# A change to a kernel

A Trainium2 kernel in raw Bass. Each change is traced through the code before it is run; then its result is given, and at the end why.

## The inputs

From the reference program:

~~~python
kernel_name = 'mk_conv_preact_d4_conv_nchw8_r2_9cd7cc'
~~~

The reference program's inputs, by name, type and shape:

~~~text
x: float32 [16, 8, 256, 256]
L1_conv_ln_gamma: float32 [128]
L1_conv_ln_beta: float32 [128]
L1_conv_in_proj_w: float32 [512, 128]
L1_conv_conv_w: float32 [256, 1, 4]
L1_conv_conv_b: float32 [256]
L1_conv_x_proj_w: float32 [72, 256]
L1_conv_dt_proj_w: float32 [256, 8]
L1_conv_dt_proj_b: float32 [256]
L1_conv_A_log: float32 [256, 32]
L1_conv_D: float32 [256]
L1_conv_out_proj_w: float32 [128, 256]
L2_conv_weight: float32 [8, 8, 3, 3]
L2_conv_bias: float32 [8]
L3_conv_weight: float32 [8, 8, 3, 3]
L3_conv_bias: float32 [8]
~~~

## The kernel

This version passes the check below. Parts that the changes do not touch are left out, as marked.

~~~python
from contextlib import ExitStack
import concourse.bass as bass
from concourse import mybir
F32 = mybir.dt.float32
BF16 = mybir.dt.bfloat16
ALU = mybir.AluOpType
ACT = mybir.ActivationFunctionType
P = 128
B, C, H, W = 16, 8, 256, 256
R = 4
TH, TW = H // R, W // R
L = TH * TW
BAND = H // (P // C)
NB = H // BAND
BANDS = BAND // R
T = 512
NC = L // T
TROWS = T // TW
CB = T // W
DI = 256
NH = DI // P
S = 32
DTR = 8
TAPS = 4
PAD = TAPS - 1
XR = 2 * S + DTR
ER = 2 * 3 * C
BORDER = -2.0
# ... lines 29 to 31 left out
C_GROUP, C_RING = 1, 4
# ... lines 33 to 35 left out
POOL_U = [2, 6, 9, 11, 14, 17, 19, 22, 25, 27]
DVE_U = [s for s in range(S) if s not in POOL_U]
ND, NP = len(DVE_U), len(POOL_U)
U_AHEAD = sum(s < U_RING for s in POOL_U)
LAG = 4
GS = 4
# ... lines 42 to 59 left out
PAD_PARTS = 4
PAD_NORM = ("joint", "z1")
PADDED_AT = ((0, 28), (4, 3))
EDGES_AT = ((1, 0), (4, 8))
LOAD_Z = (0, STORE_X2 + 1)
RAW_STATS, Z_STATS = (0, 9), (0, 14)
X1_STATS = [(5, 24 + k) for k in range(NC - 1)] + [(6, 18)]
X1_LOADS = ([(5, BASE + 2 + n) for n in range(4)], [(6, BASE + 1)])
RAW_PIECES = 4
RAW_DMAS = RAW_PIECES + 2
RAW, Z0, Z1, X1 = range(4)
# ... lines 71 to 83 left out
            work.append((0, ("gn_mean", name)))
        if VAR_AT[name] == (c, s):
            work.append((0, ("gn_var", name)))
    return work
# ... lines 88 to 93 stand in the diff
              ("dt", -1, 0), ("dt", -1, 1)]
BODY_USES = [use for c in range(NC) for s in range(S) for part, use in tensor_extras(c, s)
             if part == n_parts(use) - 1]
LAST_USES = ([("out_last", 0), ("gn_mean", "z0_last"), ("gn_var", "z0_last")] + [("conv_last", 0, k) for k in range(NC)]
             + [("gn_mean", "z1_last"), ("gn_var", "z1_last")] + [("conv_last", 1, k) for k in range(NC)])
BY_BANK = [[[use for use in uses if bank_of(use) == bank] for uses in (FIRST_USES, BODY_USES, LAST_USES)]
           for bank in range(2)]
def build(nc, x, scan_w, conv_w, const, out):
    x1_dram = nc.dram_tensor("x1_dram", (C, TH, R, R, TW), F32, kind="Internal").ap()
    x2_dram = nc.dram_tensor("x2_dram", (TH, P, TW), F32, kind="Internal").ap()
    bc_dram = nc.dram_tensor("bc_dram", (2, 2 * S, T), F32, kind="Internal").ap()
    with ExitStack() as ctx:
# ... lines 106 to 109 left out
        def sem(name):
            return ctx.enter_context(nc.semaphore(name))
        center_m = sb("center_m", [P, P])
        mean_m = sb("mean_m", [P, P])
        ident = sb("ident", [P, P])
# ... lines 115 to 127 left out
        a_neg = sb("a_neg", [P, NH * S])
        gamma = sb("gamma", [P, 1])
        beta = sb("beta", [P, 1])
        w_main = [sb(f"w_main{n}", [P, 3, P]) for n in range(2)]
        w_edge = [w_dt[0:ER + 1, n * P:(n + 1) * P] for n in range(2)]
        eps_col = sb("eps_col", [P, 1])
        raw = sb("raw", [P, BAND + 2, W])
        norm = sb("norm", [P, R + 2, W + 2])
        vmax = sb("vmax", [P, R, W + 2])
        x1 = sb("x1", [P, L])
        z = sb("z", [P, L])
        padded = sb("padded", [P, NB + 2, W + 2])
        edge = sb("edge", [2 * S, 2, T])
# ... lines 141 to 149 left out
        halo = sb("halo", [P, 4])
        spare = sb("spare", [P, 1])
# ... lines 152 to 154 left out
        cen = sb("cen", [P, T])
        xz = sb("xz", [P, 2, NH, T])
        rstd, sq = xz[:, 0, 0], xz[:, 0, 1]
# ... lines 158 to 170 left out
        proj_ps = ps("proj_ps", [P, T])
        side_ps = ps("side_ps", [P, T])
# ... lines 173 to 178 left out
        setup_v = sem("setup_v")
        setup_a = sem("setup_a")
        setup_p = sem("setup_p")
        proj_filled = sem("proj_ps_filled")
        proj_emptied = sem("proj_ps_emptied")
        side_filled = sem("side_ps_filled")
        side_emptied = sem("side_ps_emptied")
        raw_in = sem("raw_in")
        dil = sem("dilation_steps")
        x1_rows_out = sem("x1_rows_out")
        x1_in = sem("x1_patch_in")
# ... lines 190 to 196 left out
        padded_done = sem("padded_done")
        edge_in = [sem(f"edge_rows_in{k}") for k in range(2)]
        stored = sem("stored")
# ... lines 200 to 217 left out
        b_in = [sem(f"b_row_in{r}") for r in range(B_RING)]
        a_made = sem("decay")
        h_done = sem("h_done")
        kept = sem("carry_kept")
# ... lines 222 to 228 stand in the diff
                return first.index(use) + 1
            if use in last:
                return len(first) + B * len(body) + last.index(use) + 1
            return b * len(body) + len(first) + body.index(use) + 1
        def read(b, *use):
            return used(b, *use) + 1
# ... lines 235 to 244 left out
        def start_ahead(engine, *semaphores, n=1):
            for semaphore in semaphores:
                engine.sem_inc(semaphore, AHEAD * n)
# ... lines 248 to 257 left out
        def behind(c, s, n):
            at = c * S + s - n
# ... lines 260 to 263 left out
        def last_user(c, s, ring):
            n = c * S + s
            at = n - 1
# ... lines 267 to 272 left out
        def a_free(b, c, s, half):
            n = (c * S + s) * NH + half
            slot, at = a_slot(c * S + s, half), n - 1
            while a_slot(at % UNITS // NH, at % NH) != slot:
                at -= 1
            return b * UNITS + at + 1 + AHEAD * NH
# ... lines 279 to 290 stand in the diff
                sp.dma_start(dst, src).then_inc(weights_in, 16)
            load(center_m[:, :], const["center"])
            load(mean_m[:, :], const["mean"])
            load(ident[:, :], const["ident"])
# ... lines 295 to 299 left out
            for half in range(NH):
                rows = slice(half * P, (half + 1) * P)
# ... lines 302 to 312 left out
            for n in range(2):
                load(sq[:, 72 * n:72 * (n + 1)], conv_w[f"main{n}"])
            sp.wait_ge(edge_zero, 2)
            for n in range(2):
                with nc.allow_non_contiguous_dma(reason="a few weights, once"):
                    load(w_edge[n][0:ER // 2, 0:C * R:R], conv_w[f"above{n}"])
                    load(w_edge[n][ER // 2:ER, P - C * R + R - 1:P:R], conv_w[f"below{n}"])
# ... lines 320 to 336 stand in the diff
                rows = slice((NC - 1) * TROWS, TH) if part else slice(0, (NC - 1) * TROWS)
                for ch in channels:
                    sp.dma_start(x1[ch * R * R:(ch + 1) * R * R, :].rearrange("p (t w) -> p t w", w=TW)[:, rows],
                                 x1_dram[ch].rearrange("t r q w -> (r q) t w")[:, rows]).then_inc(x1_in, 16)
            def move_parts(b, c):
                sp.wait_ge(proj_emptied, read(b, "xproj", c))
# ... lines 343 to 349 left out
            def load_c(b, c, k):
                if k >= C_RING:
                    sp.wait_ge(hc_done, state(b, c, (k - C_RING) * C_GROUP + C_GROUP - 1))
                first = S + k % GROUPS * C_GROUP
                rows = bc_dram[(c + k // GROUPS) % 2, first:first + C_GROUP, :]
                sp.dma_start(c_sb[:, k % C_RING], rows.partition_broadcast(P)).then_inc(c_in[k % C_RING], 16)
            def load_b(b, j):
                if j >= B_RING:
                    sp.wait_ge(pu_made, made_by_pool(b, j - B_RING))
                row = POOL_U[j % NP]
                sp.dma_start(b_sb[:, j % B_RING, :],
                             bc_dram[j // NP % 2, row:row + 1, :].partition_broadcast(P)).then_inc(b_in[j % B_RING], 16)
            def store_x2(b, use):
                c = use[1]
                sp.wait_ge(side_emptied, read(b, *use))
                if c == 1:
                    sp.wait_ge(z_in, b * (BANDS * 16) + BANDS * 16)
                at = (c - 1) % NC
                sp.dma_start(x2_dram[at * TROWS:(at + 1) * TROWS].rearrange("t p w -> p t w"),
                             x2[:, (c + 1) % 2].rearrange("p (t w) -> p t w", w=TW)).then_inc(x2_out, 16)
            def load_z(b, k):
                if k == 0:
                    sp.wait_ge(x2_out, chunk(b, 0, 16) + 16)
                sp.dma_start(z[k * C * R:(k + 1) * C * R, :].rearrange("p (g w) -> p g w", g=NB),
                             z_source(k)).then_inc(z_in, 16)
# ... lines 375 to 384 stand in the diff
                    sp.dma_start(edge[(3 + dw) * C:(4 + dw) * C, k % 2, :].rearrange("p (g w) -> p g w", w=W),
# ... lines 386 to 407 stand in the diff
                load_c(0, 0, k)
            for j in range(B_RING + U_AHEAD):
                load_b(0, j)
            sp.sem_inc(stored, BAND * 16)
            with sp.Fori(0, B) as b:
                image_ahead, image_behind = sp.snap((b + 1) % B), sp.snap((b + (B - 1)) % B)
                for c in range(NC):
                    for s in range(S):
                        if (c, s) == (0, 0):
                            sp.wait_ge(stored, b * (BAND * 16) + BAND * 16)
# ... lines 418 to 433 left out
                        for part, places in enumerate(X1_LOADS):
                            if (c, s) == places[0]:
                                sp.wait_ge(base_done, chunk(b, NC - 2 + part))
                            if (c, s) in places:
                                n, at = C // len(places), places.index((c, s))
# ... lines 439 to 448 left out
                        if 0 <= k < BANDS:
                            store_output(b, image_behind, k)
            sp.wait_ge(stored, (B + 1) * BAND * 16)
            store_x2(B, ("out_last", 0))
            for k in range(BANDS):
                load_z(B, k)
# ... lines 455 to 463 stand in the diff
                sp.wait_ge(b_in[j % B_RING], b_loads(B, j))
        @block.gpsimd
# ... lines 466 to 472 stand in the diff
            for nothing in (zs[:, 1], x2[:, 1, :], hc[:, :, :, :]):
                pool.memset(nothing, 0.0).then_inc(setup_p, 1)
            def scale_tokens(b, c):
                pool.wait_ge(rstd_done, chunk(b, c + 1))
                pool.tensor_tensor(cen[:, :], cen[:, :], rstd[:, :], ALU.mult).then_inc(scaled, 1)
            def softplus_sum(b, c, half):
                pool.wait_ge(ln_done, chunk(b, c + 1))
                pool.tensor_tensor(dt[:, (c + 1) % 2, half], xz[:, 0, half], xz[:, 1, half],
                                   ALU.add).then_inc(dt_done, 1)
            def dt_times_x(b, c, half):
                pool.wait_ge(dt_done, chunk(b, c + 1, NH) - (NH - 1 - half))
                pool.wait_ge(silu_done, chunk(b, c + 1))
                at = (c + 1) % 2
                pool.tensor_tensor(dtx[:, at, half], dt[:, at, half], xc[:, half], ALU.mult).then_inc(dtx_done, 1)
# ... lines 487 to 496 stand in the diff
                    pool.wait_ge(dtx_done, chunk(b, c, NH))
                pool.wait_ge(b_in[j % B_RING], b_loads(b, j))
                if c or s >= U_RING:
                    pool.wait_ge(h_done, state(b, *behind(c, s, U_RING), NH))
                pool.tensor_tensor(u_in[:, s % U_RING], dtx[:, c % 2],
# ... lines 502 to 508 stand in the diff
            for half in range(NH):
                dt_times_x(0, -1, half)
            start_ahead(pool, hc_done, pu_made)
# ... lines 512 to 514 left out
            with pool.Fori(0, B) as b:
                for c in range(NC):
                    for s in range(S):
# ... lines 518 to 522 left out
                        pool.tensor_tensor(hc[:, ring_at(c * S + s, HC_RING)], h[:, ring_at(c * S + s, H_RING)],
                                           c_sb[:, s // C_GROUP % C_RING, s % C_GROUP:s % C_GROUP + 1, :].broadcast_to([P, NH, T]),
                                           ALU.mult).then_inc(hc_done, 1)
# ... lines 526 to 531 left out
                                dt_times_x(b, c, half)
                        if (s + U_RING) % S in POOL_U:
                            make_u(b, *behind(c, s, -U_RING))
                        if 1 <= c <= BANDS and s == ADD_DILATED:
# ... lines 536 to 541 stand in the diff
            act.wait_ge(select_in, 16)
            for k, s in enumerate(DVE_U):
                made = act.activation(select[:, k * P:(k + 1) * P], x1[0:3 * S, s * P:(s + 1) * P], ACT.Copy)
            made.then_inc(setup_a, 1)
            act.wait_ge(setup_v, 1)
            def group_deviation(b, name):
                lo, hi = NORMS[name]
                at = norm_number(b, name) * GS
                act.wait_ge(side_filled, used(b, "gn_mean", name))
                act.activation(g_mean[:, lo:hi], side_ps[:, 0:hi - lo], ACT.Copy, scale=-1.0).then_inc(side_emptied, 1)
                act.wait_ge(side_emptied, read(b, "gn_mean", name))
# ... lines 553 to 555 left out
                act.wait_ge(gs, at + 2)
# ... lines 557 to 559 left out
            def group_rstd(b, name):
                lo, hi = NORMS[name]
                act.wait_ge(side_filled, used(b, "gn_var", name))
                act.activation(g_log[:, lo:hi], side_ps[:, 0:hi - lo], ACT.Ln, bias=eps_col[:, :]).then_inc(side_emptied, 1)
                act.wait_ge(side_emptied, read(b, "gn_var", name))
# ... lines 565 to 572 left out
            def halo_scales(number):
                for side in range(2):
                    keep, fill = halo_keep[:, 2 * side:2 * side + 1], halo_keep[:, 2 * side + 1:2 * side + 2]
                    act.activation(halo[:, 2 * side:2 * side + 1], keep, ACT.Identity,
                                   scale=g_rstd[:, RAW:RAW + 1]).then_inc(dil, 1)
                    act.activation(halo[:, 2 * side + 1:2 * side + 2], keep, ACT.Identity, bias=fill,
                                   scale=g_shift[:, RAW:RAW + 1]).then_inc(dil, 1)
# ... lines 580 to 589 left out
            def layer_norm(b, c):
# ... lines 591 to 596 left out
                act.activation(u_ln[:, PAD:], cen[:, :], ACT.Identity, bias=beta[:, :],
                               scale=gamma[:, :]).then_inc(u_done, 1)
            def copy_x(b, c, half):
                act.wait_ge(proj_filled, used(b, "x", c, half))
                act.activation(xz[:, 0, half], proj_ps[:, :], ACT.Identity,
                               bias=conv_bias[:, half:half + 1]).then_inc(proj_emptied, 1)
# ... lines 603 to 618 left out
            def softplus_in(b, c, half):
                act.wait_ge(proj_filled, used(b, "dt", c, half))
                act.activation(xz[:, 0, half], proj_ps[:, :], ACT.Abs, bias=dt_bias[:, half:half + 1])
                act.activation(xz[:, 1, half], proj_ps[:, :], ACT.Relu,
                               bias=dt_bias[:, half:half + 1]).then_inc(proj_emptied, 1)
            def softplus_log(b, c):
                act.wait_ge(proj_emptied, read(b, "dt", c, NH - 1))
                act.activation(xz[:, 0], xz[:, 0], ACT.Exp, scale=-1.0).then_inc(exp_done, 1)
                act.wait_ge(exp_done, chunk(b, c + 1))
                act.activation(xz[:, 0], xz[:, 0], ACT.Ln, bias=1.0).then_inc(ln_done, 1)
            def make_decay(b, c, s):
                if s == 0:
                    act.wait_ge(dt_done, chunk(b, c, NH))
                for half in range(NH):
                    act.wait_ge(h_done, a_free(b, c, s, half))
                    at = half * S + s
                    act.activation(a_ps[:, a_slot(c * S + s, half)], dt[:, c % 2, half], ACT.Exp,
                                   scale=a_neg[:, at:at + 1]).then_inc(a_made, 1)
            def keep(b, c, s):
                act.wait_ge(h_done, state(b, c, s, NH))
                act.activation(carry[:, :, s:s + 1], h[:, ring_at(c * S + s, H_RING), :, T - 1:T], ACT.Copy).then_inc(kept, 1)
            def normed(kind, dst, src):
                return act.activation(dst, src, ACT.Identity, bias=g_shift[:, kind:kind + 1],
                                      scale=g_rstd[:, kind:kind + 1])
            def normalise_band(number, k):
                act.wait_ge(dil, number * DIL + 4 + 6 * k + (k > 0))
                first, last = (1 if k == 0 else 0), (R + 1 if k == BANDS - 1 else R + 2)
                normed(RAW, norm[:, first:last, 1:W + 1], raw[:, k * R + first:k * R + last, :]).then_inc(dil, 1)
                if k in (0, BANDS - 1):
                    side, row = (0, 0) if k == 0 else (1, R + 1)
# ... lines 649 to 667 stand in the diff
                act.activation(x2[:, at % 2], x1[:, at * T:(at + 1) * T], ACT.Identity, bias=g_shift[:, X1:X1 + 1],
                               scale=base_scale[:, :]).then_inc(base_done, 1)
            def make_g1(b, c):
                at = (c + 2) % NC
                act.wait_ge(proj_filled, used(b, "center", c))
                normed(X1, g1[:, :], x1[:, at * T:(at + 1) * T]).then_inc(g1_done, 1)
            def pad(b, n, part):
                rows = NB // PAD_PARTS
                first = part * rows
                normed(Z0 + n, padded[:, 1 + first:1 + first + rows, 1:W + 1].rearrange("p g (w q) -> p g q w", q=R),
                       z[:, first * W:(first + rows) * W].rearrange("p (g q w) -> p g q w", g=rows, q=R)
                       ).then_inc(padded_done, 1)
            group_deviation(0, "raw_first")
# ... lines 681 to 689 stand in the diff
            token_rstd(0, -1)
            layer_norm(0, -1)
            for half in range(NH):
                copy_x(0, -1, half)
# ... lines 694 to 703 left out
            with act.Fori(0, B) as b:
                make_decay(b, 0, 0)
                for c in range(NC):
                    for s in range(S):
# ... lines 708 to 739 left out
                        for n in range(2):
                            part = c * S + s - PADDED_AT[n][0] * S - PADDED_AT[n][1]
# ... lines 742 to 754 left out
            residual(B, ("out_last", 0))
            for n, name in enumerate(("z0_last", "z1_last")):
                group_deviation(B, name)
                group_rstd(B, name)
                for part in range(PAD_PARTS):
# ... lines 760 to 769 stand in the diff
                pe.wait_ge(proj_emptied if bank_of(use) == 0 else side_emptied, used(b, *use))
            def group_product(b, name, rhs):
                lo, hi = NORMS[name]
                for n in range(lo, hi):
                    mm = pe.matmul(side_ps[:, n - lo:n - lo + 1], (group_z if n in (Z0, Z1) else group_m)[:, :],
                                   rhs(n), start=True, stop=True, skip_group_check=True)
                mm.then_inc(side_filled, 1)
# ... lines 777 to 784 left out
            def center(b, c):
                pe.wait_ge(g1_done, chunk(b, c + 1))
                take_scratch(b, "center", c)
                pe.matmul(proj_ps[:, :], center_m[:, :], g1[:, :], start=True, stop=True).then_inc(proj_filled, 1)
            def variance(b, c):
                take_scratch(b, "var", c)
                pe.matmul(proj_ps[:, :], mean_m[:, :], sq[:, :], start=True, stop=True).then_inc(proj_filled, 1)
# ... lines 792 to 811 left out
            def dt_proj(b, c, half):
                pe.wait_ge(hi_done, chunk(b, c + 1))
                take_scratch(b, "dt", c, half)
                pe.matmul(proj_ps[:, :], w_dt[2 * S:XR, half * P:(half + 1) * P], dt_rows[2 * S:XR, :],
                          start=True, stop=True).then_inc(proj_filled, 1)
            def out_proj(b, use, half):
# ... lines 818 to 824 left out
                else:
                    pe.matmul(side_ps[:, :], ident[:, :], x2[:, (c + 1) % 2],
                              start=False, stop=True, skip_group_check=True).then_inc(side_filled, 1)
            def sum_states(b, c, s):
                pe.wait_ge(hc_done, state(b, c, s))
                if s == 0:
                    pe.wait_ge(gated, chunk(b, c))
                    for half in range(NH):
                        pe.matmul(y_ps[:, half], d_diag[:, half, :], xc[:, half],
                                  start=True, stop=False, skip_group_check=True)
                for half in range(NH):
                    mm = pe.matmul(y_ps[:, half], ident[:, :], hc[:, ring_at((c * S + s) % (NC * S), HC_RING), half],
# ... lines 837 to 857 stand in the diff
                    convolve(b, use, part)
                elif name in ("out", "out_last"):
                    out_proj(b, use, part)
                elif name == "x":
                    project_x(b, *at, part)
                elif name == "xproj":
                    x_proj(b, *at, part)
                else:
                    {"center": center, "var": variance, "z": project_z, "dt": dt_proj,
                     "gn_mean": group_mean, "gn_var": group_var}[name](b, *at)
            for half in range(NH):
# ... lines 869 to 874 stand in the diff
            with pe.Fori(0, B) as b:
                for c in range(NC):
                    pe.wait_ge(parts_in, chunk(b, c, 3 * 16))
                    for s in range(S):
# ... lines 879 to 892 left out
        def _(dve):
            steps = 0
            def own(ins):
                nonlocal steps
                steps += 1
                ins.then_inc(setup_v, 1)
# ... lines 899 to 924 stand in the diff
                return partition_stats(RAW, k, raw[:, 1 + 2 * k:3 + 2 * k, :].rearrange("p a w -> p (a w)"))
            def z_stats(kind, k):
                return partition_stats(kind, k, z[:, k * T:(k + 1) * T])
            def x1_stats(k):
                return partition_stats(X1, k, x1[:, k * T:(k + 1) * T])
            def group_local(b, name):
                lo, hi = NORMS[name]
                dve.wait_ge(st, norm_number(b, name) + 1)
                dve.memset(spare[:, :], 0.0)
                for n in range(lo, hi):
                    last = dve.bn_aggr(mv[:, n, :], stats[:, n, :, :])
                last.then_inc(gs, 1)
            def dilate(number, k, step):
# ... lines 938 to 957 stand in the diff
            def make_u(b, c, s):
                if s == DVE_U[0]:
                    dve.wait_ge(dtx_done, chunk(b, c, NH))
                dve.wait_ge(b_cast, made_by_vector(b, c, s))
                if c or s >= U_RING:
                    dve.wait_ge(h_done, state(b, *behind(c, s, U_RING), NH))
                dve.tensor_tensor(u_in[:, s % U_RING], dtx[:, c % 2],
                                  b_ps[:, :].unsqueeze(1).broadcast_to([P, NH, T]), ALU.mult).then_inc(u_made, 1)
            def scan(b, c, s, half):
# ... lines 967 to 978 left out
                dve.tensor_tensor_scan(h[:, r, half], a_ps[:, a_slot(c * S + s, half)], u_in[:, s % U_RING, half], start,
                                       ALU.mult, ALU.add).then_inc(h_done, 1)
            def split_rest(b, c):
                dve.wait_ge(hi_done, chunk(b, c + 1))
                dve.tensor_tensor(proj_ps[0:S, :], proj_ps[0:S, :], parts[:, 0, :], ALU.subtract).then_inc(rest_done, 1)
            def split_lo(b, c):
                dve.wait_ge(mid_done, chunk(b, c + 1))
                dve.tensor_tensor(parts[:, 2, :], proj_ps[0:S, :], parts[:, 1, :], ALU.subtract).then_inc(proj_emptied, 1)
            def gate(b, c):
                dve.wait_ge(summed, state(b, *behind(c, 0, 1)))
                dve.tensor_tensor(zs[:, (c + 1) % 2], y_ps[:, :, :], zs[:, (c + 1) % 2],
                                  ALU.mult).then_inc(gated, 1)
            dve.wait_ge(raw_in, RAW_DMAS * 16)
            for k in range(NC):
                last = raw_stats(k)
            last.then_inc(st, 1)
            dve.sem_inc(proj_emptied, 1)
            dve.sem_inc(side_emptied, 1)
# ... lines 997 to 1004 stand in the diff
            group_local(0, "x1_first")
            split_rest(0, -1)
            split_lo(0, -1)
            start_ahead(dve, u_made)
            start_ahead(dve, h_done, n=NH)
            with dve.Fori(0, B) as b:
                if 0 in DVE_U:
                    make_u(b, 0, 0)
                for c in range(NC):
                    for s in range(S):
# ... lines 1015 to 1024 left out
                        if c == RAW_STATS[0] and 0 <= s - RAW_STATS[1] < NC:
                            if s == RAW_STATS[1]:
                                dve.wait_ge(raw_in, (b + 2) * RAW_DMAS * 16)
                            raw_stats(s - RAW_STATS[1])
                        if c == Z_STATS[0] and 0 <= s - Z_STATS[1] < NC:
                            if s == Z_STATS[1]:
                                dve.wait_ge(z_in, (b + 1) * BANDS * 16)
                            last = z_stats(Z0, s - Z_STATS[1])
                            if s - Z_STATS[1] == NC - 1:
                                last.then_inc(st, 1)
                                group_local(b, "joint")
# ... lines 1036 to 1042 stand in the diff
                                group_local(b, "x1")
                        if 1 <= c <= BANDS and s in DIL_SLOTS[1:]:
                            dilate(b + 1, c - 1, DIL_SLOTS.index(s))
                        for (n, k), states in CONV_AT.items():
# ... lines 1047 to 1051 left out
            dve.wait_ge(z_in, (B + 1) * BANDS * 16)
            for k in range(NC):
                last = z_stats(Z0, k)
            last.then_inc(st, 1)
# ... lines 1056 to 1060 left out
def tables():
# ... lines 1062 to 1068 left out
    halo = np.stack([top, BORDER * (1 - top), bottom, BORDER * (1 - bottom)], axis=1)
    row = np.arange(P) // (C * R) * R + np.arange(P) % R
# ... lines 1071 to 1076 left out
def kernel(x, L1_conv_ln_gamma, L1_conv_ln_beta, L1_conv_in_proj_w, L1_conv_conv_w, L1_conv_conv_b,
# ... lines 1078 to 1094 left out
    for n, (w, bias) in enumerate(((L2_conv_weight, L2_conv_bias), (L3_conv_weight, L3_conv_bias))):
# ... lines 1096 to 1100 left out
        convs[f"bias{n}"] = np.tile(np.repeat(np.asarray(bias), R), BANDS).reshape(1, P)
    nc = bacc.Bacc("TRN2", target_bir_lowering=False, num_devices=1)
    arrays = {}
    def give(name, a):
        a = np.ascontiguousarray(a)
        arrays[name] = a
        return nc.dram_tensor(name, a.shape, mybir.dt.from_np(a.dtype), kind="ExternalInput").ap()
# ... lines 1108 to 1114 left out
~~~

## The check

Each version is built for the chip and then run in the instruction-level simulator with its race detector on. The run must end, and the outputs must be finite and agree with the reference within bounds. A version can fail by a data race, a semaphore race, a deadlock, NaN or inf, wrong values, a read of memory that it has not written, or a refusal by the build. The simulator fills memory that was never written with NaN and refuses most reads of bytes that still belong to an earlier tile.

## Change 1, to the kernel above

~~~diff
--- before.py
+++ after.py
@@ -88,6 +88,8 @@
 def n_parts(use):
     return {"x": TAPS, "conv": 4, "conv_last": 4, "out": NH + 1, "out_last": NH + 1, "xproj": NH}.get(use[0], 1)
 def bank_of(use):
+    if use[0] == "conv_last":
+        return 1 - use[2] % 2
     return 0 if use[0] in ("center", "var", "x", "z", "xproj", "dt") else 1
 FIRST_USES = [("gn_mean", "raw_first"), ("gn_var", "raw_first"), ("gn_mean", "x1_first"), ("gn_var", "x1_first"),
               ("center", -1), ("var", -1), ("x", -1, 0), ("x", -1, 1), ("z", -1, 0), ("z", -1, 1), ("xproj", -1),
@@ -222,7 +224,14 @@
         hc_done = sem("hc_done")
         summed = sem("y_summed")
         gated = sem("y_gated")
+        banks = ((proj_ps, proj_filled, proj_emptied), (side_ps, side_filled, side_emptied))
+        first_norm = sem("first_bands_normed")
+        first_max = sem("first_bands_maxima")
+        first_sum = sem("first_bands_summed")
         block = ctx.enter_context(nc.Block())
+        in_h = h[:, :, :, :].rearrange("p a b t -> p (a b t)")
+        norms = (norm[:, :, :], in_h[:, 0:(R + 2) * (W + 2)].rearrange("p (r w) -> p r w", w=W + 2))
+        vmaxs = (vmax[:, :, :], in_h[:, (R + 2) * (W + 2):(2 * R + 2) * (W + 2)].rearrange("p (r w) -> p r w", w=W + 2))
         def used(b, *use):
             first, body, last = BY_BANK[bank_of(use)]
             if use in first:
@@ -279,12 +288,32 @@
         def c_loads(b, c, k):
             return ((b * NC + c) * GROUPS + k) // C_RING * 16 + 16
         N_WEIGHTS = 33
-        X1_DMAS = 2 * C
+        X1_DMAS, X1_FIRST = 2 * C, BANDS * C
         UNITS, GROUPS = NC * S * NH, S // C_GROUP
-        SETUP_V = 4 + NH + TAPS + 2 * (9 + 6)
-        SETUP_P = 7
+        SETUP_V = 5 + NH + TAPS + 2 * (9 + 6)
+        SETUP_P = 8
+        FIRST_NORM = [2, 3, 4, 6]
         DIL_AT = [4 + 6 * (k + 1) + 1 + (k == BANDS - 1) for k in range(BANDS)]
         DIL = DIL_AT[-1]
+        def image_rows(image):
+            return x[bass.ds(image, 1)].rearrange("o c (g r) w -> (o c g) (r w)", r=BAND)
+        def load_raw_rows(engine, image, piece):
+            rows = BAND // RAW_PIECES
+            engine.dma_start(raw[:, 1 + piece * rows:1 + (piece + 1) * rows, :],
+                             image_rows(image)[:, piece * rows * W:(piece + 1) * rows * W]).then_inc(raw_in, 16)
+        def load_raw_halo(engine, image):
+            img = image_rows(image)
+            engine.dma_start(raw[1:P, 0:1, :], img[0:P - 1, (BAND - 1) * W:]).then_inc(raw_in, 16)
+            engine.dma_start(raw[0:P - 1, BAND + 1:, :], img[1:P, 0:W]).then_inc(raw_in, 16)
+        def load_first_x1(engine, k, channels):
+            engine.wait_ge(x1_rows_out, k * 16 + 16)
+            for ch in channels:
+                engine.dma_start(x1[ch * R * R:(ch + 1) * R * R, :].rearrange("p (g l w) -> p g l w", l=BANDS, w=TW)[:, :, k],
+                                 x1_dram[ch].rearrange("(g l) r q w -> l (r q) g w", l=BANDS)[k]).then_inc(x1_in, 16)
+        def store_rows(engine, image, r, first, last):
+            rows = raw[r // R * C * R + r % R:(r // R + 1) * C * R:R, 1 + first:1 + last, :]
+            dst = out[bass.ds(image, 1)].rearrange("o c (g r) w -> r (o c) g w", r=BAND)[r]
+            engine.dma_start(dst[:, first:last], rows).then_inc(stored, 16)
         @block.sync
         def _(sp):
             def load(dst, src):
@@ -320,17 +349,16 @@
                 load(w_edge[n][ER:ER + 1, :], conv_w[f"bias{n}"])
             sp.dma_start(x1[0:3 * S, :], const["select"]).then_inc(select_in, 16)
             def load_raw(image, piece):
-                img = x[bass.ds(image, 1)].rearrange("o c (g r) w -> (o c g) (r w)", r=BAND)
-                rows = BAND // RAW_PIECES
-                sp.dma_start(raw[:, 1 + piece * rows:1 + (piece + 1) * rows, :],
-                             img[:, piece * rows * W:(piece + 1) * rows * W]).then_inc(raw_in, 16)
+                load_raw_rows(sp, image, piece)
                 if piece == 0:
-                    sp.dma_start(raw[1:P, 0:1, :], img[0:P - 1, (BAND - 1) * W:]).then_inc(raw_in, 16)
-                    sp.dma_start(raw[0:P - 1, BAND + 1:, :], img[1:P, 0:W]).then_inc(raw_in, 16)
+                    load_raw_halo(sp, image)
             def store_x1_rows(number, k):
-                sp.wait_ge(dil, number * DIL + DIL_AT[k])
+                if number is None:
+                    sp.wait_ge(first_sum, k + 1)
+                else:
+                    sp.wait_ge(dil, number * DIL + DIL_AT[k])
                 sp.dma_start(x1_dram.rearrange("c (g l) r q w -> l (c g) r (q w)", l=BANDS)[k],
-                             vmax[:, :, 0:W]).then_inc(x1_rows_out, 16)
+                             (vmaxs[k % 2] if number is None else vmax)[:, :, 0:W]).then_inc(x1_rows_out, 16)
             def load_x1(number, part, channels):
                 if channels[0] == 0:
                     sp.wait_ge(x1_rows_out, number * (BANDS * 16) + BANDS * 16)
@@ -375,10 +403,12 @@
             def z_source(k):
                 return x2_dram.rearrange("t p w -> t (p w)").rearrange("(g l) (m v) -> l m g v", l=BANDS, v=W)[k]
             def load_edge(b, n, k, conv="conv"):
-                if k < 2:
+                if k >= 2:
+                    sp.wait_ge(banks[bank_of((conv, n, k - 2))][1], used(b, conv, n, k - 2))
+                if conv == "conv_last":
+                    sp.wait_ge(padded_done, (b * 2 + n) * PAD_PARTS + min(PAD_PARTS, (2 * k + 2) * PAD_PARTS // NB + 1))
+                elif k < 2:
                     sp.wait_ge(padded_done, (b * 2 + n) * PAD_PARTS + PAD_PARTS)
-                else:
-                    sp.wait_ge(side_filled, used(b, conv, n, k - 2))
                 for dw in range(3):
                     sp.dma_start(edge[dw * C:(dw + 1) * C, k % 2, :].rearrange("p (g w) -> p g w", w=W),
                                  padded[P - C * R + R - 1:P:R, CB * k:CB * (k + 1), dw:dw + W]).then_inc(edge_in[k % 2], 16)
@@ -386,22 +416,19 @@
                                  padded[0:C * R:R, CB * k + 2:CB * (k + 1) + 2, dw:dw + W]).then_inc(edge_in[k % 2], 16)
             def store_output(b, image, k, conv="conv"):
                 sp.wait_ge(side_emptied, read(b, conv, 1, NC - 1))
-                for r in range(R):
-                    rows = raw[k * C * R + r:(k + 1) * C * R:R, 1:BAND + 1, :]
-                    sp.dma_start(out_rows(image, k * R + r), rows).then_inc(stored, 16)
-            def out_rows(image, r):
-                return out[bass.ds(image, 1)].rearrange("o c (g r) w -> r (o c) g w", r=BAND)[r]
+                for r in range(k * R, (k + 1) * R):
+                    store_rows(sp, image, r, 0, BAND)
+            load_raw_rows(sp, 0, RAW_PIECES - 1)
             sp.wait_ge(setup_p, SETUP_P)
-            sp.wait_ge(setup_v, SETUP_V)
+            load_raw_halo(sp, 0)
             sp.dma_start(x2_dram.rearrange("t p w -> p t w"),
                          z[:, :].rearrange("p (t w) -> p t w", w=TW)).then_inc(x2_out, 16)
-            for piece in range(RAW_PIECES):
-                load_raw(0, piece)
+            sp.wait_ge(setup_a, 2)
             for k in range(BANDS):
-                store_x1_rows(0, k)
-            sp.wait_ge(setup_a, 2)
-            for part in range(2):
-                load_x1(0, part, range(C))
+                store_x1_rows(None, k)
+                if k:
+                    load_first_x1(sp, k - 1, range(C // 2))
+            load_first_x1(sp, BANDS - 1, range(C // 2))
             store_c(0, -1)
             move_parts(0, -1)
             for k in range(C_RING):
@@ -455,9 +482,12 @@
             for n in range(2):
                 for k in range(NC):
                     load_edge(B, n, k, "conv_last")
-            for k in range(BANDS):
-                store_output(B, B - 1, k, "conv_last")
-            sp.wait_ge(stored, (B + 2) * BAND * 16)
+            for n_done, first, last in ((NC - 2, 0, BAND - 2 * CB), (NC, BAND - 2 * CB, BAND)):
+                for k in range(n_done - 2, n_done):
+                    sp.wait_ge(banks[bank_of(("conv_last", 1, k))][2], read(B, "conv_last", 1, k))
+                for r in range(BAND if first == 0 else BAND // 2):
+                    store_rows(sp, B - 1, r, first, last)
+            sp.wait_ge(stored, (B + 1) * BAND * 16 + 2 * BAND * 16)
             for r in range(C_RING):
                 sp.wait_ge(c_in[r], c_loads(B, 0, r))
             for j in range(U_AHEAD, U_AHEAD + B_RING):
@@ -466,7 +496,8 @@
         def _(pool):
             pool.memset(w_edge[0][:, :], 0.0).then_inc(edge_zero, 1)
             pool.memset(w_edge[1][:, :], 0.0).then_inc(edge_zero, 1)
-            pool.memset(raw[:, :, :], 0.0).then_inc(setup_p, 1)
+            pool.memset(raw[:, 0:1, :], 0.0).then_inc(setup_p, 1)
+            pool.memset(raw[:, BAND + 1:, :], 0.0).then_inc(setup_p, 1)
             pool.memset(padded[:, :, :], 0.0).then_inc(setup_p, 1)
             pool.memset(edge[:, :, :], 1.0).then_inc(setup_p, 1)
             pool.memset(z[:, :], 0.0).then_inc(setup_p, 1)
@@ -487,10 +518,12 @@
             def add_dilated(number, k):
                 last = number * DIL + DIL_AT[k]
                 pool.wait_ge(dil, last - 1)
-                pool.tensor_tensor(vmax[:, :, 0:W].rearrange("p r (q w) -> p r q w", q=R),
-                                   norm[:, 1:R + 1, 1:W + 1].rearrange("p r (w q) -> p r q w", q=R),
-                                   raw[:, k * R + 1:(k + 1) * R + 1, :].rearrange("p r (w q) -> p r q w", q=R),
-                                   ALU.add).then_inc(dil, 1)
+                add_band(norm, vmax, k).then_inc(dil, 1)
+            def add_band(norm, vmax, k):
+                return pool.tensor_tensor(vmax[:, :, 0:W].rearrange("p r (q w) -> p r q w", q=R),
+                                          norm[:, 1:R + 1, 1:W + 1].rearrange("p r (w q) -> p r q w", q=R),
+                                          raw[:, k * R + 1:(k + 1) * R + 1, :].rearrange("p r (w q) -> p r q w", q=R),
+                                          ALU.add)
             def make_u(b, c, s):
                 j = pool_index(c, s)
                 if s == POOL_U[0]:
@@ -502,7 +535,10 @@
                                    b_sb[:, j % B_RING:j % B_RING + 1, :].broadcast_to([P, NH, T]),
                                    ALU.mult).then_inc(pu_made, 1)
             for k in range(BANDS):
-                add_dilated(0, k)
+                pool.wait_ge(first_max, 4 * k + 4)
+                add_band(norms[k % 2], vmaxs[k % 2], k).then_inc(first_sum, 1)
+            pool.wait_ge(first_sum, BANDS)
+            pool.sem_inc(dil, DIL - 4)
             scale_tokens(0, -1)
             for half in range(NH):
                 softplus_sum(0, -1, half)
@@ -536,6 +572,8 @@
                             add_dilated(b + 1, c - 1)
         @block.scalar
         def _(act):
+            for piece in range(RAW_PIECES - 1):
+                load_raw_rows(act, 0, piece)
             act.preload_act_table_set(LOG_EXP)
             act.wait_ge(weights_in, N_WEIGHTS * 16)
             act.activation(a_neg[:, :], a_neg[:, :], ACT.Exp).then_inc(setup_a, 1)
@@ -649,19 +687,34 @@
                     act.activation(norm[:, row:row + 1, 1:W + 1], raw[:, k * R + row:k * R + row + 1, :], ACT.Identity,
                                    bias=halo[:, 2 * side + 1:2 * side + 2],
                                    scale=halo[:, 2 * side:2 * side + 1]).then_inc(dil, 1)
+            def normalise_first(k):
+                if k == 0:
+                    act.wait_ge(dil, 4)
+                act.wait_ge(setup_v, 3 + NH + TAPS)
+                if k >= 2:
+                    act.wait_ge(first_sum, k - 1)
+                first, last = (1 if k == 0 else 0), (R + 1 if k == BANDS - 1 else R + 2)
+                normed(RAW, norms[k % 2][:, first:last, 1:W + 1],
+                       raw[:, k * R + first:k * R + last, :]).then_inc(first_norm, 1)
+                if k in (0, BANDS - 1):
+                    side, row = (0, 0) if k == 0 else (1, R + 1)
+                    act.activation(norms[k % 2][:, row:row + 1, 1:W + 1], raw[:, k * R + row:k * R + row + 1, :],
+                                   ACT.Identity, bias=halo[:, 2 * side + 1:2 * side + 2],
+                                   scale=halo[:, 2 * side:2 * side + 1]).then_inc(first_norm, 1)
             def residual(b, use):
                 c = use[1]
                 act.wait_ge(side_filled, used(b, *use))
                 act.activation(x2[:, (c + 1) % 2], side_ps[:, :], ACT.Copy).then_inc(side_emptied, 1)
             def copy_conv(b, use):
                 _, n, k = use
-                act.wait_ge(side_filled, used(b, *use))
+                bank, filled, emptied = banks[bank_of(use)]
+                act.wait_ge(filled, used(b, *use))
                 if use == ("conv", 1, 0):
                     act.wait_ge(dil, (b + 1) * DIL + DIL)
                 block_z = z[:, k * T:(k + 1) * T].rearrange("p (g q w) -> p g q w", g=CB, q=R)
                 block_o = raw[:, 1 + CB * k:1 + CB * (k + 1), :].rearrange("p g (w q) -> p g q w", q=R)
-                act.activation(block_o if n else block_z, side_ps[:, :].rearrange("p (g w q) -> p g q w", g=CB, q=R),
-                               ACT.Copy).then_inc(side_emptied, 1)
+                act.activation(block_o if n else block_z, bank[:, :].rearrange("p (g w q) -> p g q w", g=CB, q=R),
+                               ACT.Copy).then_inc(emptied, 1)
             def make_base(b, c):
                 act.wait_ge(x2_out, chunk(b, c, 16) + 16)
                 at = (c + 1) % NC
@@ -681,9 +734,12 @@
             group_rstd(0, "raw_first")
             halo_scales(0)
             for k in range(BANDS):
-                normalise_band(0, k)
+                normalise_first(k)
+            for k in range(BANDS):
+                load_first_x1(act, k, range(C // 2, C))
             group_deviation(0, "x1_first")
             group_rstd(0, "x1_first")
+            act.wait_ge(setup_v, SETUP_V)
             make_base(0, -1)
             normed(X1, g1[:, :], x1[:, 0:T]).then_inc(g1_done, 1)
             centered(0, -1)
@@ -760,10 +816,13 @@
                     pad(B, n, part)
                 for k in range(NC):
                     copy_conv(B, ("conv_last", n, k))
+            for k in range(NC - 2, NC):
+                act.wait_ge(banks[bank_of(("conv_last", 1, k))][2], read(B, "conv_last", 1, k))
+            for r in range(BAND // 2, BAND):
+                store_rows(act, B - 1, r, BAND - 2 * CB, BAND)
         @block.tensor
         def _(pe):
             pe.wait_ge(weights_in, N_WEIGHTS * 16)
-            pe.wait_ge(setup_v, SETUP_V)
             pe.wait_ge(setup_a, 2)
             pe.wait_ge(setup_p, SETUP_P)
             def take_scratch(b, *use):
@@ -837,21 +896,22 @@
                                    start=False, stop=(s == S - 1), skip_group_check=True)
                 mm.then_inc(summed, 1)
             def convolve(b, use, part):
-                _, n, k = use
+                name, n, k = use
+                bank, filled, _ = banks[bank_of(use)]
                 if part == 0:
-                    pe.wait_ge(padded_done, (b * 2 + n) * PAD_PARTS + PAD_PARTS)
+                    pe.wait_ge(padded_done, (b * 2 + n) * PAD_PARTS + (PAD_PARTS if name == "conv" else k // 2 + 1))
                     take_scratch(b, *use)
                 if part < 3:
-                    pe.matmul(side_ps[:, :].rearrange("p (g w) -> p g w", w=W), w_main[n][:, part, :],
+                    pe.matmul(bank[:, :].rearrange("p (g w) -> p g w", w=W), w_main[n][:, part, :],
                               padded[:, 1 + CB * k:1 + CB * (k + 1), part:part + W],
                               start=(part == 0), stop=False, skip_group_check=True)
                 else:
-                    pe.matmul(side_ps[:, :].rearrange("p (g w q) -> p g w q", g=CB, q=R), ident[:, :],
+                    pe.matmul(bank[:, :].rearrange("p (g w q) -> p g w q", g=CB, q=R), ident[:, :],
                               z[:, k * T:(k + 1) * T].rearrange("p (g q w) -> p g w q", g=CB, q=R),
                               start=False, stop=False, skip_group_check=True)
                     pe.wait_ge(edge_in[k % 2], b * (NC * 6 * 16) + ((n * NC + k) // 2 + 1) * (6 * 16))
-                    pe.matmul(side_ps[:, :], w_edge[n][:, :], edge[0:ER + 1, k % 2, :],
-                              start=False, stop=True, skip_group_check=True).then_inc(side_filled, 1)
+                    pe.matmul(bank[:, :], w_edge[n][:, :], edge[0:ER + 1, k % 2, :],
+                              start=False, stop=True, skip_group_check=True).then_inc(filled, 1)
             def extra(b, part, use):
                 name, *at = use
                 if name in ("conv", "conv_last"):
@@ -869,6 +929,8 @@
                 mm = pe.matmul(y_ps[:, half], ident[:, :], hc[:, 0, half], start=True, stop=False,
                                skip_group_check=True)
             for use in FIRST_USES:
+                if use[0] == "center":
+                    pe.wait_ge(setup_v, SETUP_V)
                 for part in range(n_parts(use)):
                     extra(0, part, use)
             start_ahead(pe, b_cast)
@@ -899,26 +961,30 @@
                 dve.wait_ge(setup_v, steps)
             own(dve.memset(eps_col[:, :], EPS))
             dve.wait_ge(weights_in, N_WEIGHTS * 16)
-            dve.wait_ge(setup_a, 1)
-            own(dve.tensor_scalar(a_neg[:, :], a_neg[:, :], -1.0, None, ALU.mult))
             for k in reversed(range(TAPS)):
                 own(dve.tensor_tensor(w_x[:, k, :], w_x[:, 0, :], norm[:, k, 0:DI], ALU.mult))
             for half in range(NH):
                 own(dve.tensor_scalar(d_diag[:, half, :], ident[:, :], d_skip[:, half:half + 1], None, ALU.mult))
-            own(dve.memset(norm[:, :, :], BORDER))
-            own(dve.memset(spare[:, :], 0.0))
             for n in range(2):
-                for dw in range(3):
-                    for kh in range(3):
-                        j = 72 * n + C * (3 * kh + dw)
-                        w = sq[:, j:j + C].unsqueeze(1).unsqueeze(3)
-                        at = sq[:, 144 + 16 * kh:144 + 16 * (kh + 1)].rearrange("p (l r) -> p l r", r=R).unsqueeze(2)
-                        dst = cen[:, 0:P] if kh else w_main[n][:, dw, :]
-                        own(dve.tensor_tensor(dst.rearrange("p (l c r) -> p l c r", l=BANDS, c=C),
-                                              w.broadcast_to([P, BANDS, C, R]), at.broadcast_to([P, BANDS, C, R]),
-                                              ALU.mult))
-                        if kh:
-                            own(dve.tensor_tensor(w_main[n][:, dw, :], w_main[n][:, dw, :], cen[:, 0:P], ALU.add))
+                own(dve.memset(norms[n], BORDER))
+            def prepare_weights():
+                own(dve.memset(spare[:, :], 0.0))
+                dve.wait_ge(setup_a, 1)
+                own(dve.tensor_scalar(a_neg[:, :], a_neg[:, :], -1.0, None, ALU.mult))
+                convolution_weights()
+            def convolution_weights():
+                for n in range(2):
+                    for dw in range(3):
+                        for kh in range(3):
+                            j = 72 * n + C * (3 * kh + dw)
+                            w = sq[:, j:j + C].unsqueeze(1).unsqueeze(3)
+                            at = sq[:, 144 + 16 * kh:144 + 16 * (kh + 1)].rearrange("p (l r) -> p l r", r=R).unsqueeze(2)
+                            dst = cen[:, 0:P] if kh else w_main[n][:, dw, :]
+                            own(dve.tensor_tensor(dst.rearrange("p (l c r) -> p l c r", l=BANDS, c=C),
+                                                  w.broadcast_to([P, BANDS, C, R]), at.broadcast_to([P, BANDS, C, R]),
+                                                  ALU.mult))
+                            if kh:
+                                own(dve.tensor_tensor(w_main[n][:, dw, :], w_main[n][:, dw, :], cen[:, 0:P], ALU.add))
             def partition_stats(kind, k, src):
                 return dve.bn_stats(stats[:, kind, k, :], src)
             def raw_stats(k):
@@ -938,20 +1004,28 @@
                 at = 4 + 6 * k + (k > 0) + (k in (0, BANDS - 1)) + step + 1
                 dve.wait_ge(dil, number * DIL + at - 1)
                 row = R // 2 * ((step - 1) % 2)
+                if k and step == 1:
+                    dve.wait_ge(x1_rows_out, number * (BANDS * 16) + k * 16)
+                max_of_3(norm[:, :, :], vmax[:, :, :], row, step).then_inc(dil, 1)
+            def max_of_3(norm, vmax, row, step):
                 wide, tall = norm[:, row:row + R // 2, :], vmax[:, row:row + R // 2, 0:W]
                 if step <= 2:
-                    if k and step == 1:
-                        dve.wait_ge(x1_rows_out, number * (BANDS * 16) + k * 16)
                     rows_of_3 = bass.AP(wide.tensor, wide.offset, [*wide.ap, (W + 2, 3)])
-                    ins = dve.tensor_reduce(vmax[:, row:row + R // 2, :], rows_of_3, mybir.AxisListType.X, ALU.max)
-                else:
-                    columns_of_3 = bass.AP(tall.tensor, tall.offset, [*tall.ap, (1, 3)])
-                    ins = dve.tensor_reduce(norm[:, 1 + row:1 + row + R // 2, 1:W + 1], columns_of_3,
-                                            mybir.AxisListType.X, ALU.max)
-                ins.then_inc(dil, 1)
+                    return dve.tensor_reduce(vmax[:, row:row + R // 2, :], rows_of_3, mybir.AxisListType.X, ALU.max)
+                columns_of_3 = bass.AP(tall.tensor, tall.offset, [*tall.ap, (1, 3)])
+                return dve.tensor_reduce(norm[:, 1 + row:1 + row + R // 2, 1:W + 1], columns_of_3,
+                                         mybir.AxisListType.X, ALU.max)
+            def dilate_first(k, step):
+                if step == 1:
+                    dve.wait_ge(first_norm, FIRST_NORM[k])
+                    if k >= 2:
+                        dve.wait_ge(x1_rows_out, (k - 1) * 16)
+                dve.wait_ge(first_max, 4 * k + step - 1)
+                row = R // 2 * ((step - 1) % 2)
+                max_of_3(norms[k % 2], vmaxs[k % 2], row, step).then_inc(first_max, 1)
             def conv_stats(b, use):
                 k = use[2]
-                dve.wait_ge(side_emptied, read(b, *use))
+                dve.wait_ge(banks[bank_of(use)][2], read(b, *use))
                 last = z_stats(Z1, k)
                 if k == NC - 1:
                     last.then_inc(st, 1)
@@ -997,8 +1071,9 @@
             group_local(0, "raw_first")
             for k in range(BANDS):
                 for step in range(1, 5):
-                    dilate(0, k, step)
-            dve.wait_ge(x1_in, X1_DMAS * 16)
+                    dilate_first(k, step)
+            prepare_weights()
+            dve.wait_ge(x1_in, X1_FIRST * 16)
             for k in range(NC):
                 last = x1_stats(k)
             last.then_inc(st, 1)
@@ -1036,7 +1111,7 @@
                         if (c, s) in X1_STATS:
                             k = X1_STATS.index((c, s))
                             if k in (0, NC - 1):
-                                dve.wait_ge(x1_in, (b + 1) * X1_DMAS * 16 + (k // (NC - 1) + 1) * C * 16)
+                                dve.wait_ge(x1_in, X1_FIRST * 16 + b * (X1_DMAS * 16) + (k // (NC - 1) + 1) * C * 16)
                             last = x1_stats(k)
                             if k == NC - 1:
                                 last.then_inc(st, 1)
~~~

### Trace

1. The diff, hunk by hunk.
   - `bank_of` sends `conv_last` to bank `1 - k % 2`.
   - New `banks`, `first_norm`, `first_max` and `first_sum`. `norms` and `vmaxs` get second copies inside `h`.
   - Constants: SETUP_V 5+, SETUP_P 8, X1_FIRST = BANDS*C, FIRST_NORM.
   - Helpers: `load_raw_rows`, `load_raw_halo`, `load_first_x1` and `store_rows`, usable from SP and ACT.
   - SP: `load_raw`, `store_x1_rows(None, k)`, `load_edge` and the prologue order change, and so do the final stores.
   - Pool: the raw memset is split into two halo rows. `add_band` is added, with `sem_inc(dil, DIL - 4)`.
   - ACT: first raw loads, `normalise_first`, half of the first x1 loads, `copy_conv` by bank, half of the last stores.
   - PE: the `setup_v` wait moves to "center", and `convolve` works by bank.
   - DVE: weight preparation comes after the first dilation. `dilate_first` is added, `conv_stats` goes by bank, and the x1_in thresholds change.

2. Setup counts. DVE increments setup_v for eps_col (1), TAPS, NH and two norm memsets, which gives 3+NH+TAPS. This is exactly the wait in `normalise_first`. Then come spare, a_neg and 30 weight steps, 5+NH+TAPS+30 in all, equal to SETUP_V. Pool increments setup_p for two raw rows, padded, edge, z and three in the loop, so 8. Both agree.

3. Does the raw load collide with a memset? Rows 1..16 are loaded by DMA, while Pool now clears only rows 0 and 17. The halo DMAs overlap those rows and follow `sp.wait_ge(setup_p, SETUP_P)`. There are 4 pieces plus 2 halos, the six that `dve.wait_ge(raw_in, RAW_DMAS * 16)` asks for. That wait needs the full total, so it does not matter which queue lands first.

4. Second buffers in `h`. The norm copy takes 6*258 = 1548 fp32 and the vmax copy 1032, ending at 2580. Each h slot holds NH*T = 1024 fp32, so three slots are needed. H_RING is in lines left out. Both memsets of `norms` precede ACT's writes through setup_v. The band steps run on 0,1,0,1; each reuse at k=2,3 has ACT wait `first_sum >= k-1`, so Pool has finished reading norms[k%2]. The first scan comes after `dve.wait_ge(x1_in, X1_FIRST * 16)`, which in turn follows every row store out of vmaxs. The reuse of h is ordered.

5. dil. ACT raises it to 4. Pool adds 26 after first_sum is 4, and DIL is 4+24+1+1 = 30. Could Pool's addition satisfy ACT's `wait_ge(dil, 4)`? It needs first_sum, which needs `normalise_first(0)`, which follows that wait, so no. Image 1 continues at 34 as before.

6. x1_rows_out. In the old prologue, `dilate(0, k, 1)` waited for x1_rows_out >= k*16 before writing vmax, and store k waited for that dilation. Only one row store was ever in flight.
   Now SP does, for k=0: wait first_sum 1, issue store 0 from vmaxs[0]. For k=1: wait first_sum 2, issue store 1 from vmaxs[1], and only then `load_first_x1(sp, 0, ...)` with `engine.wait_ge(x1_rows_out, 16)`.
   Does anything make store 1 wait for store 0 to land? SP's line is `sp.wait_ge(first_sum, k + 1)`. First_sum 2 comes from Pool after first_max 8. In `dilate_first` the x1_rows_out wait applies only at `k >= 2`, and ACT's normalise_first(1) has none. So store 0 and store 1 may both be in flight.

7. What can satisfy the value 16? Both stores increment x1_rows_out by 16, as up to sixteen engine completions each. The Trainium skill's DMA page states that completion is not FIFO per issuing engine, and that two in-flight DMAs on one semaphore can fill each other's counts. Ten increments from store 0 and six from store 1 give 16 while parts of band 0 are not in x1_dram. SP then reads `x1_dram[...][0]`.

8. The same at the other waits. DVE at k=2 waits `x1_rows_out >= 16` before overwriting vmaxs[0], which store 0 reads. Store 1 may be in flight there, since its own trigger, first_sum 2, does not depend on DVE k=2. At k=2 on SP, store 2 is issued before the wait for 32. Store 2 needs DVE's band 2, which waited for only 16, so stores 1 and 2 overlap. At k=3, 32 has the same trouble with store 2. ACT's `load_first_x1(act, k, ...)` waits at 16, 32, 48 are exposed likewise. Only 64 is the full total. The suspicion stands.

9. x1_in. The first total is 4 bands * 4 channels from SP plus 4 * 4 from ACT, 32 DMAs, which equals BANDS*C = 32. The later wait starts from X1_FIRST*16 and adds b*16 DMAs plus 8 or 16. The sums agree. The select constants in x1 are read before setup_a 2, which SP waits for; ACT is itself the reader.

10. PE. The early gn matmuls need no setup_v product in the printed lines. "center" now waits for SETUP_V, ahead of w_x, w_main and d_diag uses. No cycle appears: DVE's `prepare_weights` waits for only setup_a 1, and ACT waits SETUP_V after group_rstd of x1_first, whose statistics DVE issues after preparation.

11. conv_last padded counts. `convolve` k reads g = 2k and 2k+1, part k//2, and waits for k//2+1. `load_edge` k reads up to g = 2k+2: k=1 gives 4*4//16+1 = 2, k=6 gives 4, k=7 is capped at 4. All are covered.

12. conv_last banks. Even k uses side_ps and odd k proj_ps; filled, emptied and BY_BANK all go through `bank_of`. Edge slot k%2 is freed through the bank of k-2, the same parity. This closes.

13. Final stores. Rows 0..11 need blocks 0..5, and the wait on k=4 and k=5 covers both banks. Rows 12..15 wait for k=6 and 7. DMAs number 16+8 on SP and 8 on ACT, 32 = 2*BAND, matching the last wait, which is a full total.

14. Weighing. Arithmetic, bank routing and buffer reuse hold in the printed lines, with H_RING unseen. The certain flaw is x1_rows_out: from band 1 on, two row stores on one semaphore are outstanding while 16, 32 and 48 are waited for. The forecast is that the race detector reports a semaphore race in the prologue, ahead of any wrong value.

Verdict before the run: it fails with a semaphore race (chance of passing: 14 in 100).

### Result

The version failed with a semaphore race.

~~~text
SemaphoreRace: SP (I-96) increments semaphore 112:x1_rows_out from 16 to 32 and is not ordered after DVE (I-14791)'s wait for it >= 16, which can be met by SP (I-94) (incremented it to 16) and also by this update: on hardware the wait may pass after either.
~~~

## Trying a fix

Steps 6 to 8 found this: SP I-94 and I-96 are row stores 0 and 1, and DVE I-14791 is the `k >= 2` wait for 16. Store k must start after store k-1 landed; one SP wait orders the increments for the DVE, SP and ACT waits alike.

~~~diff
--- before.py
+++ after.py
@@ -356,4 +356,6 @@
                 if number is None:
                     sp.wait_ge(first_sum, k + 1)
+                    if k:
+                        sp.wait_ge(x1_rows_out, k * 16)
                 else:
                     sp.wait_ge(dil, number * DIL + DIL_AT[k])
~~~

Store k now starts only after `x1_rows_out` has reached k * 16, so its increment follows all those that the earlier waits counted. SP waits only for its own issued stores, so no cycle arises, and the total stays at 64 for image 1. Both band buffers and the split loads stay. The remaining risk is a second fault that this race hid: the ring size of `h`, or the last convolutions over two banks. Chance of passing: 82 in 100.

The patched version passed the check.

The pass confirms the cause and the one added SP wait. It was not run on a chip. The patch cures the fault: while all row stores share `x1_rows_out` and the waits for 16, 32 and 48 stay, each store's increment has to come after the earlier ones. A semaphore per store, with the waits changed to match, would do as well and would let two row stores overlap, which the patch does not. The double buffers and split loads stay. `H_RING` stays unseen, though this check raised nothing there.

## Why change 1 failed

The rule follows from the Trainium skill's DMA page and the message: a wait for part of a count that DMAs share is safe only if each uncounted increment is ordered after that wait or after the increments it counted.

Before the change, `dilate` waited for `k * 16` before it reused the single `vmax`, which kept one store in flight at a time.

A chip could be harmed too: DVE could overwrite `vmaxs[0]` while store 0 reads it, or `load_first_x1` could read rows of `x1_dram` that have not landed (not run).

The trace in hindsight. The verdict before the run was right. Step 6 decided it: it found that band 1 has no wait on a row store. Steps 7 and 8 followed the shared count to DVE's wait for 16. These three steps hold.

Step 9 is thin where it closes on "ACT is itself the reader". ACT's loads are held by the row-store wait, and SP issues those stores after `sp.wait_ge(setup_a, 2)`.

Step 4 rested on the unseen `H_RING`. The patched version keeps the same buffers in `h` and passes, so that doubt is settled for this check.

To carry over. When a change double-buffers the source of DMAs that share one completion semaphore, check whether the old single-buffer wait was what kept them one at a time. If two can now be in flight, a wait for less than the total of all issued may be met by the wrong one.
